# A change to a kernel

A Trainium2 kernel in Tile for eight cores. Each change is traced through the code before it is run; then its result is given, and at the end why.

## The inputs

From the reference program:

~~~python
kernel_name = 'mk_audio_tower_d1_tok_audfeat1024_r4_910d22'
~~~

The reference program's inputs, by name, type and shape, before any split over the cores:

~~~text
x: bfloat16 [32, 250, 256]
L0_tok_ln_gamma: bfloat16 [512]
L0_tok_ln_beta: bfloat16 [512]
L0_tok_W: bfloat16 [256, 512]
L0_tok_b: bfloat16 [256]
L0_attn_W_q: bfloat16 [256, 256]
L0_attn_W_k: bfloat16 [256, 256]
L0_attn_W_v: bfloat16 [256, 256]
L0_attn_b_q: bfloat16 [256]
L0_attn_b_k: bfloat16 [256]
L0_attn_b_v: bfloat16 [256]
L0_ffn_shared_up: bfloat16 [1024, 256]
L0_ffn_shared_gate: bfloat16 [1024, 256]
L0_ffn_shared_down: bfloat16 [256, 1024]
L0_ffn_routed_up: bfloat16 [7, 1024, 256]
L0_ffn_routed_gate: bfloat16 [7, 1024, 256]
L0_ffn_routed_down: bfloat16 [7, 256, 1024]
L0_ffn_router_w: bfloat16 [7, 256]
~~~

## The kernel

This version passes the check below.

~~~python
from concourse import bass, mybir
from concourse.dve_ops import TENSOR_TENSOR_REDUCE
from concourse.masks import make_identity
F32 = mybir.dt.float32
BF = mybir.dt.bfloat16
F16 = mybir.dt.float16
I32 = mybir.dt.int32
ACT = mybir.ActivationFunctionType
ALU = mybir.AluOpType
AX = mybir.AxisListType
CORES = ("core_a", "core_b", "hbm")
NB, T, D, FI, E, DFF = 4, 125, 256, 512, 7, 1024
TOK = NB * T
SL = 2 * TOK
GROUP = [list(range(8))]
GROUPS = [[7], [0, 1], [2, 3, 4], [5, 6]]
def input_shard_spec():
    return {
        "x": (CORES, None, None),
        "L0_ffn_shared_gate": (CORES, None),
        "L0_ffn_shared_up": (CORES, None),
        "L0_ffn_shared_down": (None, CORES),
        "L0_ffn_routed_gate": (None, CORES, None),
        "L0_ffn_routed_up": (None, CORES, None),
        "L0_ffn_routed_down": (None, None, CORES),
    }
def two(ap):
    return ap.rearrange("p (j t) -> p j t", j=2)
def kernel(tc, ins, outs):
    nc = tc.nc
    with (
        tc.sbuf_pool(name="const", bufs=1) as cp,
        tc.sbuf_pool(name="work", bufs=2) as wp,
        tc.psum_pool(name="psum", bufs=1) as pp,
    ):
        k = Kernel(tc, nc, ins, outs[0], cp, wp, pp)
        with tc.manual_schedule(engines={nc.tensor.engine, nc.scalar.engine, nc.vector.engine, nc.gpsimd.engine}):
            with tc.sbuf_pool(name="early", bufs=1) as ep:
                k.front(ep)
            with tc.sbuf_pool(name="late", bufs=1, reuse_waits="tile") as lp:
                k.ffn(lp)
class Kernel:
    def __init__(self, tc, nc, ins, out, cp, wp, pp):
        self.tc, self.nc, self.ins, self.out = tc, nc, ins, out
        self.cp, self.wp, self.pp = cp, wp, pp
    def bank(self, shape, dt, tag="g"):
        return self.pp.tile(shape, dt, name=tag, tag=tag, bufs=4 if tag == "g" else 2)
    def front(self, ep):
        nc, ins, cp, wp, tc = self.nc, self.ins, self.cp, self.wp, self.tc
        zero = ep.tile([128, 512], BF, name="zero")
        nc.vector.memset(zero[:], 0.0)
        xt = ep.tile([T, NB, FI], BF, name="xt")
        wtok = ep.tile([128, 2, FI], BF, name="wtok")
        for b in range(NB):
            nc.sync.dma_start(out=xt[:, b, :], in_=ins["x"][b].rearrange("(t r) c -> t (r c)", r=2))
        gb = cp.tile([8, 128], BF, name="gb")
        rows = cp.tile([16, 128], BF, name="rows")
        nc.scalar.dma_start(out=gb[0:4, :], in_=ins["L0_tok_ln_gamma"].rearrange("(c p) -> c p", p=128))
        nc.scalar.dma_start(out=gb[4:8, :], in_=ins["L0_tok_ln_beta"].rearrange("(c p) -> c p", p=128))
        nc.scalar.dma_start(out=wtok[:], in_=ins["L0_tok_W"].rearrange("(k p) f -> p k f", p=128))
        nc.scalar.preload_act_table_set("natural_log_exp_and_others")
        ident = self.ident = cp.tile([128, 128], BF, name="ident")
        make_identity(nc, ident[:])
        eps = cp.tile([128, 1], F32, name="eps")
        nc.gpsimd.memset(eps[:], 1e-5)
        ones = cp.tile([1, 128], BF, name="ones")
        nc.gpsimd.memset(ones[:], 1.0)
        btok = cp.tile([1, D], BF, name="btok")
        nc.gpsimd.dma_start(out=btok[:], in_=ins["L0_tok_b"].rearrange("(o d) -> o d", o=1))
        nc.gpsimd.dma_start(out=rows[0:2, :], in_=ins["L0_attn_b_q"].rearrange("(c p) -> c p", p=128))
        nc.gpsimd.dma_start(out=rows[2:16, :], in_=ins["L0_ffn_router_w"].rearrange("e (c p) -> (e c) p", p=128))
        bv = cp.tile([T, D], BF, name="bv")
        nc.gpsimd.dma_start(out=bv[:], in_=ins["L0_attn_b_v"].rearrange("(o d) -> o d", o=1).broadcast_to([T, D]))
        wq = ep.tile([128, 2, D], BF, name="wq")
        wk = ep.tile([128, 2, D], BF, name="wk")
        wv = ep.tile([128, 2, D], BF, name="wv")
        gn = ep.tile([128, 8, D], BF, name="gn")
        un = ep.tile([128, 8, D], BF, name="un")
        dn = ep.tile([128, 2, 8, 128], BF, name="dn")
        nc.sync.dma_start(out=gn[:, 7, :], in_=ins["L0_ffn_shared_gate"][:, :])
        nc.sync.dma_start(out=un[:, 7, :], in_=ins["L0_ffn_shared_up"][:, :])
        nc.sync.dma_start(out=dn[:, :, 7, :], in_=ins["L0_ffn_shared_down"].rearrange("(k p) f -> p k f", p=128))
        nc.sync.dma_start(out=wq[:], in_=ins["L0_attn_W_q"].rearrange("(k p) f -> p k f", p=128))
        nc.sync.dma_start(out=wk[:], in_=ins["L0_attn_W_k"].rearrange("(k p) f -> p k f", p=128))
        nc.sync.dma_start(out=wv[:], in_=ins["L0_attn_W_v"].rearrange("(k p) f -> p k f", p=128))
        for a, b in ((0, 2), (2, 7)):
            nc.sync.dma_start(out=gn[:, a:b, :], in_=ins["L0_ffn_routed_gate"][a:b].rearrange("e p h -> p e h"))
            nc.sync.dma_start(out=un[:, a:b, :], in_=ins["L0_ffn_routed_up"][a:b].rearrange("e p h -> p e h"))
            for k in range(2):
                nc.sync.dma_start(out=dn[:, k, a:b, :], in_=ins["L0_ffn_routed_down"][a:b, k * 128:(k + 1) * 128, :].rearrange("e p f -> p e f"))
        mine = self.mine = [ep.tile([128, len(g), 768], BF, name=f"mine{i}") for i, g in enumerate(GROUPS)]
        full = self.full = [cp.tile([128, 8, len(g), 768], BF, name=f"full{i}") for i, g in enumerate(GROUPS)]
        self.w = {e: full[i][:, :, j, :] for i, g in enumerate(GROUPS) for j, e in enumerate(g)}
        self.nw = 0
        def warm(n):
            junk = self.pp.tile([128, 512], F32, name="junk", tag=f"acc{self.nw % 2}")
            self.nw += 1
            for _ in range(n):
                nc.tensor.matmul(junk[:], zero[:, 0:128], zero[:], start=True, stop=True)
        halves = []
        def wtrans(e):
            i, j = next((i, g.index(e)) for i, g in enumerate(GROUPS) if e in g)
            p = self.pp.tile([128, 768], BF, name="wt", tag=f"acc{self.nw % 2}")
            self.nw += 1
            for k in range(2):
                nc.tensor.transpose(p[:, k * 128:(k + 1) * 128], gn[:, e, k * 128:(k + 1) * 128], ident[:])
            for k in range(2):
                nc.tensor.transpose(p[:, 256 + k * 128:256 + (k + 1) * 128], un[:, e, k * 128:(k + 1) * 128], ident[:])
            for k in range(2):
                nc.tensor.transpose(p[:, 512 + k * 128:512 + (k + 1) * 128], dn[:, k, e, :], ident[:])
            for h in range(2):
                halves.append(lambda h=h: nc.scalar.copy(mine[i][:, j, h * 384:(h + 1) * 384], p[:, h * 384:(h + 1) * 384]))
        def evac(n=1):
            for _ in range(n):
                halves.pop(0)()
        def stats(src, mv, j, name):
            st = wp.tile([T, 6], F32, name=name + "st")
            nc.vector.bn_stats(st[:], src)
            return lambda: nc.vector.bn_aggr(mv[:, j, :], st[:])
        def rsqrt(mv, name):
            r = wp.tile([T, 2], F32, name=name + "rs")
            nc.scalar.activation(r[:], mv[:, :, 1], ACT.Ln, bias=eps[0:T, :])
            nc.scalar.activation(r[:], r[:], ACT.Exp, scale=-0.5)
            return r
        def normalise(dst, src, mv, r, j):
            nc.vector.tensor_scalar(dst, src, mv[:, j, 0:1], r[:, j:j + 1], ALU.subtract, ALU.mult)
        h1 = self.h2 = cp.tile([T, NB, D], F32, name="h1")
        hnT = ep.tile([128, 2, TOK], BF, name="hnT")
        xn = [ep.tile([T, 2, FI], BF, name=f"xn{g}") for g in range(2)]
        hn = [x[:, :, 0:D] for x in xn]
        xnT = [ep.tile([128, 4, 2, T], BF, name=f"xnT{g}") for g in range(2)]
        mv1 = [wp.tile([T, 2, 2], F32, name=f"mv1{g}") for g in range(2)]
        mv2 = [wp.tile([T, 2, 2], F32, name=f"mv2{g}") for g in range(2)]
        mv3 = [wp.tile([T, 2, 2], F32, name=f"mv3{g}") for g in range(2)]
        wtT = ep.tile([128, 4, D], BF, name="wtT")
        wtg = ep.tile([128, 4, D], BF, name="wtg")
        colf = cp.tile([128, 4], F32, name="colf")
        colb = cp.tile([128, 4], BF, name="colb")
        brow = cp.tile([1, D], BF, name="brow")
        S = [slice(2 * g * T, (2 * g + 2) * T) for g in range(2)]
        B2 = [slice(2 * g, 2 * g + 2) for g in range(2)]
        def x_transpose(g, j):
            p = self.bank([128, 4, T + 1], BF)
            for c in range(4):
                nc.tensor.transpose(p[:, c, 0:T], xn[g][:, j, c * 128:(c + 1) * 128], ident[0:T, 0:T])
            return lambda: (nc.scalar.copy if j else nc.vector.tensor_copy)(xnT[g][:, :, j, :], p[:, :, 0:T])
        def project(g, j):
            q = self.bank([T, D], F32)
            for c in range(4):
                nc.tensor.matmul(q[:], xnT[g][:, c, j, :], wtg[:, c, :], start=(c == 0), stop=False)
            nc.tensor.matmul(q[:], ones[:, 0:T], brow[:], start=False, stop=True)
            return lambda: nc.scalar.activation(h1[:, 2 * g + j, :], q[:], ACT.Relu)
        def hn_transpose(g):
            p = self.bank([128, 2, 2, T + 1], BF)
            for c in range(2):
                for j in range(2):
                    nc.tensor.transpose(p[:, c, j, 0:T], hn[g][:, j, c * 128:(c + 1) * 128], ident[0:T, 0:T])
            nc.vector.tensor_copy(hnT[:, :, S[g]].rearrange("p c (j t) -> p c j t", j=2), p[:, :, :, 0:T])
        qT = ep.tile([128, 2, TOK], BF, name="qT")
        kT = ep.tile([128, 2, TOK], BF, name="kT")
        bqs = cp.tile([128, 2], BF, name="bqs")
        rwt = cp.tile([128, 14], BF, name="rwt")
        self.rw = rwt[:].rearrange("p (e c) -> p c e", c=2)
        vt = ep.tile([T, NB, D], BF, name="vt")
        pe = ep.tile([T, NB, T], BF, name="pe")
        peT = ep.tile([T, NB, T], BF, name="peT")
        nmax = cp.tile([T, NB], F32, name="nmax")
        rinv = cp.tile([T, NB], F32, name="rinv")
        onec = cp.tile([128, 1], BF, name="onec")
        nc.gpsimd.memset(onec[:], 1.0)
        hn3 = self.hn3 = cp.tile([T, NB, D], F16, name="hn3")
        hn3T = self.hn3T = cp.tile([128, 2, TOK], BF, name="hn3T")
        ident16 = self.ident16 = cp.tile([128, 128], F16, name="ident16")
        nc.gpsimd.tensor_copy(ident16[:], ident[:])
        def qk(g):
            pk = self.bank([128, 2, 2 * T], F32)
            pq = self.bank([128, 2, 2 * T], F32)
            for p, w in ((pk, wk), (pq, wq)):
                for m in range(2):
                    for k in range(2):
                        nc.tensor.matmul(p[:, m, :], w[:, k, m * 128:(m + 1) * 128], hnT[:, k, S[g]], start=(k == 0), stop=(k == 1))
            nc.scalar.copy(kT[:, :, S[g]], pk[:])
            return lambda: nc.vector.tensor_scalar(qT[:, :, S[g]], pq[:], 0.0625, None, ALU.mult)
        def values(g):
            p = self.bank([T, 2, D], F32, "m")
            for j in range(2):
                b = 2 * g + j
                for k in range(2):
                    nc.tensor.matmul(p[:, j, :], hnT[:, k, b * T:(b + 1) * T], wv[:, k, :], start=(k == 0), stop=(k == 1))
            return lambda: nc.scalar.copy(vt[:, B2[g], :], p[:])
        def scores(g):
            sp = self.bank([T, 2, T], F32)
            for j in range(2):
                b = 2 * g + j
                kb = slice(b * T, (b + 1) * T)
                for k in range(2):
                    nc.tensor.matmul(sp[:, j, :], bqs[:, k:k + 1].broadcast_to([128, T]), kT[:, k, kb], start=(k == 0), stop=False)
                for k in range(2):
                    nc.tensor.matmul(sp[:, j, :], qT[:, k, kb], kT[:, k, kb], start=False, stop=(k == 1))
            return sp
        def rowmax(g, sp):
            nc.vector.tensor_reduce(nmax[:, B2[g]], sp[:], axis=AX.X, op=ALU.max, negate=True)
            for j in range(2):
                b = 2 * g + j
                nc.scalar.activation(pe[:, b, :], sp[:, j, :], ACT.Exp, bias=nmax[:, b:b + 1])
        def probs(g):
            p = self.bank([T, 2, T + 1], BF)
            for j in range(2):
                nc.tensor.transpose(p[:, j, 0:T], pe[:, 2 * g + j, :], ident[0:T, 0:T])
            nc.vector.tensor_copy(peT[:, B2[g], :], p[:, :, 0:T])
        def attend(g):
            z = self.bank([T, 2], F32, "m")
            p = self.bank([T, 2, D], F32)
            for j in range(2):
                nc.tensor.matmul(z[:, j:j + 1], peT[:, 2 * g + j, :], onec[0:T, :], start=True, stop=True)
            for j in range(2):
                b = 2 * g + j
                nc.tensor.matmul(p[:, j, :], peT[:, b, :], vt[:, b, :], start=True, stop=True)
            nc.vector.reciprocal(rinv[:, B2[g]], z[:])
            for j in range(2):
                b = 2 * g + j
                nc.vector.scalar_tensor_tensor(h1[:, b, :], p[:, j, :], rinv[:, b:b + 1], h1[:, b, :], ALU.mult, ALU.add)
        def stats3(g):
            fs = [stats(h1[:, 2 * g + j, :], mv3[g], j, "c") for j in range(2)]
            for f in fs:
                f()
            return rsqrt(mv3[g], "c")
        def ln3(g, r):
            for j in range(2):
                b = 2 * g + j
                normalise(hn3[:, b, :], h1[:, b, :], mv3[g], r, j)
        def hn3_transpose(g):
            p = self.bank([128, 2, 2, T + 1], F16)
            for j in range(2):
                for c in range(2):
                    nc.tensor.transpose(p[:, c, j, 0:T], hn3[:, 2 * g + j, c * 128:(c + 1) * 128], ident16[0:T, 0:T])
            nc.vector.tensor_copy(hn3T[:, :, S[g]].rearrange("p c (j t) -> p c j t", j=2), p[:, :, :, 0:T])
        gather = tc.collective(replica_groups=GROUP, shared_outs=[f[:] for f in full], sems=len(GROUPS))
        cc = gather.__enter__()
        def send(i):
            cc.remote_dma_broadcast_einops(full[i][:], mine[i][:], remote_sem=cc.sems[i], repeat="R p e f -> S p R e f")
        warm(8)
        rp = self.bank([128, 8], BF, "m")
        nc.tensor.transpose(rp[:], gb[:], ident[0:8, 0:8])
        a0 = stats(xt[:, 0, :], mv1[0], 0, "a")
        a1 = stats(xt[:, 1, :], mv1[0], 1, "a")
        a0()
        a1()
        r = rsqrt(mv1[0], "a")
        a0 = stats(xt[:, 2, :], mv1[1], 0, "a")
        nc.vector.tensor_copy(colf[:], rp[:, 0:4])
        nc.vector.tensor_copy(colb[:], rp[:, 4:8])
        for j in range(2):
            normalise(xn[0][:, j, :], xt[:, j, :], mv1[0], r, j)
        a0()
        for h in range(2):
            p = self.bank([128, 2, D], BF)
            for c in range(2):
                for k in range(2):
                    nc.tensor.transpose(p[:, c, k * 128:(k + 1) * 128], wtok[:, k, (2 * h + c) * 128:(2 * h + c + 1) * 128], ident[:])
            nc.scalar.copy(wtT[:, 2 * h:2 * h + 2, :], p[:])
        a1 = stats(xt[:, 3, :], mv1[1], 1, "a")
        a1()
        t0 = x_transpose(0, 0)
        t1 = x_transpose(0, 1)
        warm(2)
        for c in range(4):
            (nc.vector if c % 2 else nc.gpsimd).tensor_scalar(wtg[:, c, :], wtT[:, c, :], colf[:, c:c + 1], None, ALU.mult)
        t0()
        r = rsqrt(mv1[1], "a")
        t1()
        for j in range(2):
            normalise(xn[1][:, j, :], xt[:, 2 + j, :], mv1[1], r, j)
        bp = self.bank([1, D], F32, "m")
        nc.tensor.matmul(bp[:], ones[:, 0:1], btok[:], start=True, stop=False)
        for c in range(4):
            nc.tensor.matmul(bp[:], colb[:, c:c + 1], wtT[:, c, :], start=False, stop=(c == 3))
        nc.scalar.copy(brow[:], bp[:])
        u0 = project(0, 0)
        u1 = project(0, 1)
        t0 = x_transpose(1, 0)
        t1 = x_transpose(1, 1)
        u0()
        t0()
        u1()
        t1()
        a0 = stats(h1[:, 0, :], mv2[0], 0, "b")
        a1 = stats(h1[:, 1, :], mv2[0], 1, "b")
        a0()
        a1()
        wtrans(7)
        u0 = project(1, 0)
        u1 = project(1, 1)
        r = rsqrt(mv2[0], "b")
        u0()
        u1()
        for j in range(2):
            normalise(hn[0][:, j, :], h1[:, j, :], mv2[0], r, j)
        a0 = stats(h1[:, 2, :], mv2[1], 0, "b")
        a1 = stats(h1[:, 3, :], mv2[1], 1, "b")
        a0()
        a1()
        evac(2)
        send(0)
        wtrans(0)
        rp = self.bank([128, 16], BF, "m")
        nc.tensor.transpose(rp[:], rows[:], ident[0:16, 0:16])
        hn_transpose(0)
        nc.vector.tensor_scalar(bqs[:], rp[:, 0:2], 0.0625, None, ALU.mult)
        nc.vector.tensor_copy(rwt[:], rp[:, 2:16])
        r = rsqrt(mv2[1], "b")
        for j in range(2):
            normalise(hn[1][:, j, :], h1[:, 2 + j, :], mv2[1], r, j)
        evac(1)
        q0 = qk(0)
        q0()
        v0 = values(0)
        hn_transpose(1)
        v0()
        wtrans(1)
        for b in range(NB):
            nc.gpsimd.tensor_add(h1[:, b, :], h1[:, b, :], bv[:])
        sp0 = scores(0)
        rowmax(0, sp0)
        q1 = qk(1)
        q1()
        v1 = values(1)
        evac(1)
        probs(0)
        evac(1)
        sp1 = scores(1)
        rowmax(1, sp1)
        v1()
        evac(1)
        send(1)
        wtrans(2)
        attend(0)
        evac(1)
        wtrans(3)
        probs(1)
        r0 = stats3(0)
        evac(1)
        attend(1)
        wtrans(4)
        evac(1)
        ln3(0, r0)
        r1 = stats3(1)
        evac(1)
        nc.scalar.preload_act_table_set("silu_and_others")
        hn3_transpose(0)
        wtrans(5)
        ln3(1, r1)
        evac(2)
        hn3_transpose(1)
        evac(2)
        self.router()
        wtrans(6)
        evac(2)
        send(2)
        send(3)
        for i in range(len(GROUPS)):
            cc.wait_inc(cc.sems[i], 16, acquire=[full[i][:]])
        gather.__exit__(None, None, None)
    def router(self):
        nc, cp = self.nc, self.cp
        lp = self.bank([T, NB, E], F32, "m")
        for b in range(NB):
            for k in range(2):
                nc.tensor.matmul(lp[:, b, :], self.hn3T[:, k, b * T:(b + 1) * T], self.rw[:, k, :], start=(k == 0), stop=(k == 1))
        iot = cp.tile([T, 2, NB, E], F32, name="iot")
        nc.gpsimd.iota(iot[:], pattern=[[0, 2], [0, NB], [1, E]], base=0, channel_multiplier=0, allow_small_or_imprecise_dtypes=True)
        lg = cp.tile([T, NB, 8], F32, name="lg")
        nc.gpsimd.memset(lg[:, :, E:], -3.0e38)
        nc.vector.tensor_copy(lg[:, :, 0:E], lp[:])
        mx = cp.tile([T, NB, 8], F32, name="mx")
        ix = cp.tile([T, NB, 8], mybir.dt.uint32, name="ix")
        for b in range(NB):
            nc.vector.max(mx[:, b, :], lg[:, b, :])
        for b in range(NB):
            nc.vector.max_index(ix[:, b, :], mx[:, b, :], lg[:, b, :])
        top = ix[:, :, 0:2].rearrange("p b i -> p i b").unsqueeze(3).broadcast_to([T, 2, NB, E])
        oh = self.oh = cp.tile([T, 2, NB, E], F32, name="oh")
        lt = cp.tile([T, 2, NB, E], F32, name="lt")
        mk = self.mk = cp.tile([T, NB, E], BF, name="mk")
        cm = self.cm = cp.tile([T, NB, E], BF, name="cm")
        nc.vector.tensor_tensor(oh[:], iot[:], top, ALU.is_equal)
        nc.vector.tensor_tensor(lt[:], iot[:], top, ALU.is_gt)
        nc.vector.tensor_tensor(mk[:], oh[:, 0], oh[:, 1], ALU.add)
        nc.vector.tensor_tensor(cm[:], lt[:, 0], lt[:, 1], ALU.add)
        ld = self.ld = cp.tile([T, NB, E], F32, name="ld")
        nc.vector.tensor_tensor(ld[:], lg[:, :, 0:E], mx[:, :, 0:1].broadcast_to([T, NB, E]), ALU.subtract)
        self.th = cp.tile([T, NB, E], F32, name="th")
    def slots_pe(self):
        nc = self.nc
        mk, cm = self.mk, self.cm
        sl = self.sl = self.bank([T, NB, E], F32, "m")
        nc.tensor.matmul(sl[:], self.upper[0:T, 0:T], mk[:], start=True, stop=False)
        for b in range(3):
            nc.tensor.matmul(sl[:, b + 1:, :], self.allone[0:T, 0:T], mk[:, b:b + 1, :].broadcast_to([T, 3 - b, E]), start=False, stop=False, skip_group_check=True)
        for b in range(NB):
            nc.tensor.matmul(sl[:], self.allone[0:T, 0:T], cm[:, b:b + 1, :].broadcast_to([T, NB, E]), start=False, stop=(b == 3))
        cn = self.cn = self.bank([T, 2, E], F32, "m")
        for i, src in enumerate((mk, cm)):
            for b in range(NB):
                nc.tensor.matmul(cn[:, i, :], self.allone[0:T, 0:T], src[:, b, :], start=(b == 0), stop=(b == 3))
    def ffn(self, lp):
        tc, nc, cp, wp, pp = self.tc, self.nc, self.cp, self.wp, self.pp
        allone = self.allone = cp.tile([128, 128], BF, name="allone")
        nc.gpsimd.memset(allone[:], 1.0)
        upper = self.upper = cp.tile([128, 128], BF, name="upper")
        nc.gpsimd.affine_select(upper[:], allone[:], pattern=[[1, 128]], compare_op=ALU.is_gt, fill=0.0, base=0, channel_multiplier=-1)
        slots16 = cp.tile([T, SL], F16, name="slots16")
        nc.gpsimd.iota(slots16[:], pattern=[[1, SL]], base=0, channel_multiplier=0, allow_small_or_imprecise_dtypes=True)
        slotid = cp.tile([T, 8], F32, name="slotid")
        nc.gpsimd.iota(slotid[:], pattern=[[T, 8]], base=0, channel_multiplier=1, allow_small_or_imprecise_dtypes=True)
        xg = cp.tile([128, 2, SL + TOK], BF, name="xg")
        nc.gpsimd.memset(xg[:, :, SL:], 0.0)
        yt = [cp.tile([128, 2, TOK], BF, name=f"yt{i}") for i in range(2)]
        for t in yt:
            nc.gpsimd.memset(t[:], 0.0)
        acc = [pp.tile([T, 2, D], F32, name=f"acc{g}", tag=f"acc{g}") for g in range(2)]
        P = cp.tile([T, NB, SL], F16, name="P")
        s12 = cp.tile([T, 2, NB], F32, name="s12")
        cnt = cp.tile([1, 2, 8], I32, name="cnt")
        rng = cp.tile([T, 2, E], F32, name="rng")
        hbufs = [cp.tile([128, 8, TOK], BF, name="hs0"), lp.tile([128, 8, TOK], BF, name="hs1")]
        def slots_dve():
            nc.vector.memset(cnt[:], 1)
            tmp = cp.tile([T, 2, NB, E], F32, name="tmp")
            nc.vector.tensor_tensor(tmp[:], self.oh[:], self.sl[:].unsqueeze(1).broadcast_to([T, 2, NB, E]), ALU.mult)
            nc.vector.reduce_sum(s12[:], tmp[:], axis=AX.X)
            nc.vector.tensor_scalar(cnt[:, 0, 0:E], self.cn[0:1, 0, :], 1.0, None, ALU.max)
            nc.vector.tensor_copy(cnt[:, 1, 0:E], self.cn[0:1, 1, :])
            nc.vector.tensor_copy(rng[:, 0, :], self.cn[:, 1, :])
            nc.vector.tensor_tensor(rng[:, 1, :], self.cn[:, 0, :], rng[:, 0, :], ALU.add)
        pq = [wp.tile([T, TOK], F16, name=f"pq{i}", bufs=1) for i in range(2)]
        def build_p(h, b):
            c = slice(h * TOK, (h + 1) * TOK)
            q = pq[b % 2]
            nc.vector.tensor_scalar(q[:], slots16[:, c], s12[:, 0, b:b + 1], None, ALU.is_equal)
            nc.vector.tensor_scalar(P[:, b, c], slots16[:, c], s12[:, 1, b:b + 1], None, ALU.is_equal)
            if b % 2:
                for x in (b - 1, b):
                    nc.vector.tensor_tensor(P[:, x, c], P[:, x, c], pq[x % 2][:], ALU.add)
        def dispatch(h):
            for d in range(2):
                p = self.bank([128, TOK], F32, "m")
                for b in range(NB):
                    nc.tensor.matmul(p[:], self.hn3[:, b, d * 128:(d + 1) * 128], P[:, b, h * TOK:(h + 1) * TOK], start=(b == 0), stop=(b == 3))
                nc.scalar.copy(xg[:, d, h * TOK:(h + 1) * TOK], p[:])
        w = self.w[7]
        hs = hbufs[0]
        def sgate(r):
            g = self.bank([128, TOK], F32)
            u = self.bank([128, TOK], F32)
            for k in range(2):
                nc.tensor.matmul(g[:], w[:, r, k * 128:(k + 1) * 128], self.hn3T[:, k, :], start=(k == 0), stop=(k == 1))
            for k in range(2):
                nc.tensor.matmul(u[:], w[:, r, 256 + k * 128:256 + (k + 1) * 128], self.hn3T[:, k, :], start=(k == 0), stop=(k == 1))
            s = wp.tile([128, TOK], BF, name="s")
            v = wp.tile([128, TOK], BF, name="v")
            nc.scalar.activation(s[:], g[:], ACT.Silu)
            nc.scalar.copy(v[:], u[:])
            nc.vector.tensor_tensor(hs[:, r, :], s[:], v[:], ALU.mult)
        def sdown(r):
            for b in range(NB):
                nc.tensor.matmul(acc[b // 2][:, b % 2, :], hs[:, r, b * T:(b + 1) * T], w[:, r, 512:768],
                                 start=(r == 0 and b % 2 == 0), stop=False, skip_group_check=True)
        why = "counts and offsets of a 500-token top-2 dispatch, clamped to at least 1 when written"
        def load_regs(eng, row, lo, hi):
            return nc.values_load_multi_w_load_instructions(
                cnt[0:1, row, :], engines=[eng.engine], min_val=lo, max_val=hi, skip_runtime_bounds_check_because=why)[1]
        def widths(eng):
            ns = load_regs(eng, 0, 1, TOK)
            for i in range(0, 8, 4):
                eng.move_shape([eng.shape_register(e) for e in range(i, i + 4)], [[(1, ns[e]), (1, 1), (1, 1), (1, 1)] for e in range(i, i + 4)])
        pieces = [(h, b) for h in range(2) for b in range(NB)]
        for r in range(10):
            if r < 8:
                sgate(r)
            if r == 0:
                nc.scalar.activation(self.th[:], self.ld[:], ACT.Tanh, scale=0.5)
            if r == 1:
                self.slots_pe()
                slots_dve()
            if r >= 1 and pieces:
                build_p(*pieces.pop(0))
            if r == 4:
                widths(nc.tensor)
            if r == 5:
                widths(nc.scalar)
            if r == 6:
                dispatch(0)
            if r >= 2:
                sdown(r - 2)
        widths(nc.vector)
        offv = load_regs(nc.vector, 1, 0, SL)
        def dyn(eng, e, ap):
            return ap.shape_from_register(eng.shape_register(e))
        W = cp.tile([T, NB, E], F16, name="W")
        ws = cp.tile([T, 8], F32, name="ws")
        em = cp.tile([T, 8, E], F32, name="em")
        def weight_ops():
            v = nc.vector
            ex = cp.tile([T, NB, E], F32, name="ex")
            den = cp.tile([T, NB, E], F32, name="den")
            zs = cp.tile([T, NB], F32, name="zs")
            ts = cp.tile([T, NB], F32, name="ts")
            em2 = cp.tile([T, 8, E], F32, name="em2")
            sid = slotid[:].unsqueeze(2).broadcast_to([T, 8, E])
            return [
                lambda: v.tensor_scalar(den[:], self.th[:], -1.0, 1.0, ALU.mult, ALU.add),
                lambda: v.reciprocal(den[:], den[:]),
                lambda: v.scalar_tensor_tensor(ex[:], self.th[:], 1.0, den[:], ALU.add, ALU.mult),
                lambda: v.reduce_sum(zs[:], ex[:], axis=AX.X),
                lambda: v.tensor_tensor(ex[:], ex[:], self.mk[:], ALU.mult),
                lambda: v.reduce_sum(ts[:], ex[:], axis=AX.X),
                lambda: v.scalar_tensor_tensor(ts[:], zs[:], 1e-9, ts[:], ALU.mult, ALU.add),
                lambda: v.reciprocal(ts[:], ts[:]),
                lambda: v.tensor_tensor(W[:], ex[:], ts[:].unsqueeze(2).broadcast_to([T, NB, E]), ALU.mult),
                lambda: v.tensor_tensor(em[:], sid, rng[:, 0:1, :].broadcast_to([T, 8, E]), ALU.is_ge),
                lambda: v.tensor_tensor(em2[:], sid, rng[:, 1:2, :].broadcast_to([T, 8, E]), ALU.is_lt),
                lambda: v.tensor_tensor(em[:], em[:], em2[:], ALU.mult),
            ]
        def block(s):
            p = self.bank([T, TOK + E], F32)
            for b in range(NB):
                one = P[:, b, s * T:(s + 1) * T]
                nc.tensor.matmul(p[:, b * T:(b + 1) * T], one, self.ident16[0:T, 0:T], start=True, stop=True, skip_group_check=True)
            for b in range(NB):
                one = P[:, b, s * T:(s + 1) * T]
                nc.tensor.matmul(p[:, TOK:], one, W[:, b, :], start=(b == 0), stop=(b == 3), skip_group_check=True)
            nc.scalar.copy(cs[:, s, :], p[:, 0:TOK])
            nc.vector.tensor_tensor(em[:, s, :], p[:, TOK:], em[:, s, :], ALU.mult)
            nc.vector.reduce_sum(ws[:, s:s + 1], em[:, s, :], axis=AX.X)
        ya = lp.tile([128, 2, SL + TOK], BF, name="ya")
        ys = lp.tile([T, 8, D], BF, name="ys")
        cs = lp.tile([T, 8, TOK], BF, name="cs")
        xes, hss, ms = {}, {}, {}
        def fetch(e):
            xes[e] = wp.tile([128, 2, TOK], BF, name="xe")
            nc.vector.tensor_copy(xes[e][:], xg[:, :, 0:TOK] if e == 0 else xg[:, :, bass.ds(offv[e], TOK)])
        def rgate(e, r):
            pe = lambda ap: dyn(nc.tensor, e, ap)
            w, x = self.w[e], xes[e]
            if r == 0:
                hss[e] = hbufs[(e + 1) % 2]
            g = self.bank([128, TOK], F32)
            u = self.bank([128, TOK], F32)
            for k in range(2):
                nc.tensor.matmul(pe(g[:]), w[:, r, k * 128:(k + 1) * 128], pe(x[:, k, :]), start=(k == 0), stop=(k == 1))
            for k in range(2):
                nc.tensor.matmul(pe(u[:]), w[:, r, 256 + k * 128:256 + (k + 1) * 128], pe(x[:, k, :]), start=(k == 0), stop=(k == 1))
            s = wp.tile([128, TOK], BF, name="s")
            nc.scalar.activation(dyn(nc.scalar, e, s[:]), dyn(nc.scalar, e, g[:]), ACT.Silu)
            dv = lambda ap: dyn(nc.vector, e, ap)
            nc.vector.custom_op(TENSOR_TENSOR_REDUCE, out=dv(hss[e][:, r, :]), in0=dv(u[:]), in1=dv(s[:]), s0=0.0, s1=1.0)
        def rdown(e, r):
            pe = lambda ap: dyn(nc.tensor, e, ap)
            w = self.w[e]
            if r == 0:
                ms[e] = [self.bank([128, TOK], F32, "m") for c in range(2)]
            for c in range(2):
                nc.tensor.matmul(pe(ms[e][c][:]), w[:, r, 512 + c * 128:512 + (c + 1) * 128], pe(hss[e][:, r, :]), start=(r == 0), stop=(r == 7))
            if r == 7:
                y = yt[e % 2]
                for c in range(2):
                    nc.scalar.activation(dyn(nc.scalar, e, y[:, c, :]), dyn(nc.scalar, e, ms[e][c][:]), ACT.Copy)
                nc.vector.tensor_copy(ya[:, :, bass.ds(offv[e], TOK)], y[:])
        def slots_major(s):
            p = self.bank([T, D], BF)
            for c in range(2):
                nc.tensor.transpose(p[:, c * 128:(c + 1) * 128], ya[:, c, s * T:(s + 1) * T], self.ident[:])
            if s % 2:
                nc.vector.tensor_scalar(ys[:, s, :], p[:], ws[:, s:s + 1], None, ALU.mult)
            else:
                nc.scalar.activation(ys[:, s, :], p[:], ACT.Copy, scale=ws[:, s:s + 1])
        fetch(0)
        dispatch(1)
        pending = []
        wops = weight_ops()
        when = [(2, 1), (2, 4), (2, 7), (3, 2), (3, 5), (4, 1), (4, 4), (4, 7)]
        for e in range(E):
            for r in range(8):
                rgate(e, r)
                if (e, r) == (0, 2):
                    fetch(1)
                if r == 2 and 1 <= e < E - 1:
                    fetch(e + 1)
                if wops:
                    wops.pop(0)()
                if (e, r) in when:
                    block(when.index((e, r)))
                if e == 6 and r >= 4:
                    slots_major(r - 4)
                pending.append((e, r))
                while len(pending) > (3 if pending[0][1] == 0 else 2):
                    rdown(*pending.pop(0))
        for x in pending:
            rdown(*x)
        def add_block(b, s):
            nc.tensor.matmul(acc[b // 2][:, b % 2, :], cs[:, s, b * T:(b + 1) * T], ys[:, s, :], start=False, stop=(s == 7), skip_group_check=True)
        for s in range(4):
            for b in range(NB):
                add_block(b, s)
        for s in range(4, 8):
            slots_major(s)
        fin = [lp.tile([T, 2, D], BF, name=f"fin{g}") for g in range(2)]
        allf = [lp.tile([T, 8, 2, D], BF, name=f"allf{g}") for g in range(2)]
        for g in range(2):
            for s in range(4, 8):
                for j in range(2):
                    add_block(2 * g + j, s)
            nc.vector.tensor_tensor(fin[g][:], acc[g][:], self.h2[:, 2 * g:2 * g + 2, :], ALU.add)
        with tc.collective(replica_groups=GROUP, shared_outs=[a[:] for a in allf], sems=2) as cc:
            for g in range(2):
                cc.remote_dma_broadcast_einops(allf[g][:], fin[g][:], remote_sem=cc.sems[g], repeat="R p b f -> S p R b f")
            for g in range(2):
                cc.wait_inc(cc.sems[g], 16, acquire=[allf[g][:]])
        o = self.out.rearrange("(r g b) t d -> g t r b d", r=8, g=2)
        for g in range(2):
            for r in range(8):
                (nc.sync if r % 2 else nc.scalar).dma_start(out=o[g][:, r], in_=allf[g][:, r])
~~~

## The check

Each version is built for the chip and then run in the instruction-level simulator with its race detector on. The run must end, and the outputs must be finite and agree with the reference within bounds. A version can fail by a data race, a semaphore race, a deadlock, NaN or inf, wrong values, a read of memory that it has not written, or a refusal by the build. The simulator fills memory that was never written with NaN and refuses most reads of bytes that still belong to an earlier tile. Tile gives a tile its slot at its first write; tiles of one tag take their slots in the order in which the code first writes them, while other ready work may be reordered; a deadlock over slots is found when the kernel is built.

## Change 1, to the kernel above

~~~diff
--- before.py
+++ after.py
@@ -448,6 +448,12 @@
                 for b in range(NB):
                     nc.tensor.matmul(p[:], self.hn3[:, b, d * 128:(d + 1) * 128], P[:, b, h * TOK:(h + 1) * TOK], start=(b == 0), stop=(b == 3))
                 nc.scalar.copy(xg[:, d, h * TOK:(h + 1) * TOK], p[:])
+        ring = []
+        def next_bank(shape, dt):
+            ring.append(0)
+            i = (len(ring) - 1) % 6
+            return self.bank(shape, dt) if i < 4 or self.last else pp.tile(shape, dt, name="ga", tag=f"acc{i - 4}")
+        self.last = False
         w = self.w[7]
         hs = hbufs[0]
         def sgate(r):
@@ -465,7 +471,7 @@
         def sdown(r):
             for b in range(NB):
                 nc.tensor.matmul(acc[b // 2][:, b % 2, :], hs[:, r, b * T:(b + 1) * T], w[:, r, 512:768],
-                                 start=(r == 0 and b % 2 == 0), stop=False, skip_group_check=True)
+                                 start=(r == 0 and b % 2 == 0), stop=(r == 7), skip_group_check=True)
         why = "counts and offsets of a 500-token top-2 dispatch, clamped to at least 1 when written"
         def load_regs(eng, row, lo, hi):
             return nc.values_load_multi_w_load_instructions(
@@ -475,7 +481,7 @@
             for i in range(0, 8, 4):
                 eng.move_shape([eng.shape_register(e) for e in range(i, i + 4)], [[(1, ns[e]), (1, 1), (1, 1), (1, 1)] for e in range(i, i + 4)])
         pieces = [(h, b) for h in range(2) for b in range(NB)]
-        for r in range(10):
+        for r in range(9):
             if r < 8:
                 sgate(r)
             if r == 0:
@@ -491,10 +497,11 @@
                 widths(nc.scalar)
             if r == 6:
                 dispatch(0)
-            if r >= 2:
+            if r == 7:
+                widths(nc.vector)
+                offv = load_regs(nc.vector, 1, 0, SL)
+            if 2 <= r < 8:
                 sdown(r - 2)
-        widths(nc.vector)
-        offv = load_regs(nc.vector, 1, 0, SL)
         def dyn(eng, e, ap):
             return ap.shape_from_register(eng.shape_register(e))
         W = cp.tile([T, NB, E], F16, name="W")
@@ -523,7 +530,7 @@
                 lambda: v.tensor_tensor(em[:], em[:], em2[:], ALU.mult),
             ]
         def block(s):
-            p = self.bank([T, TOK + E], F32)
+            p = next_bank([T, TOK + E], F32)
             for b in range(NB):
                 one = P[:, b, s * T:(s + 1) * T]
                 nc.tensor.matmul(p[:, b * T:(b + 1) * T], one, self.ident16[0:T, 0:T], start=True, stop=True, skip_group_check=True)
@@ -531,8 +538,9 @@
                 one = P[:, b, s * T:(s + 1) * T]
                 nc.tensor.matmul(p[:, TOK:], one, W[:, b, :], start=(b == 0), stop=(b == 3), skip_group_check=True)
             nc.scalar.copy(cs[:, s, :], p[:, 0:TOK])
-            nc.vector.tensor_tensor(em[:, s, :], p[:, TOK:], em[:, s, :], ALU.mult)
-            nc.vector.reduce_sum(ws[:, s:s + 1], em[:, s, :], axis=AX.X)
+            wops.append(lambda: nc.vector.tensor_tensor(em[:, s, :], p[:, TOK:], em[:, s, :], ALU.mult))
+            if s == 7:
+                wops.append(lambda: nc.vector.reduce_sum(ws[:], em[:], axis=AX.X))
         ya = lp.tile([128, 2, SL + TOK], BF, name="ya")
         ys = lp.tile([T, 8, D], BF, name="ys")
         cs = lp.tile([T, 8, TOK], BF, name="cs")
@@ -545,8 +553,8 @@
             w, x = self.w[e], xes[e]
             if r == 0:
                 hss[e] = hbufs[(e + 1) % 2]
-            g = self.bank([128, TOK], F32)
-            u = self.bank([128, TOK], F32)
+            g = next_bank([128, TOK], F32)
+            u = next_bank([128, TOK], F32)
             for k in range(2):
                 nc.tensor.matmul(pe(g[:]), w[:, r, k * 128:(k + 1) * 128], pe(x[:, k, :]), start=(k == 0), stop=(k == 1))
             for k in range(2):
@@ -575,19 +583,26 @@
                 nc.vector.tensor_scalar(ys[:, s, :], p[:], ws[:, s:s + 1], None, ALU.mult)
             else:
                 nc.scalar.activation(ys[:, s, :], p[:], ACT.Copy, scale=ws[:, s:s + 1])
-        fetch(0)
-        dispatch(1)
         pending = []
         wops = weight_ops()
         when = [(2, 1), (2, 4), (2, 7), (3, 2), (3, 5), (4, 1), (4, 4), (4, 7)]
+        fetch(0)
         for e in range(E):
+            self.last = e == E - 1
             for r in range(8):
                 rgate(e, r)
-                if (e, r) == (0, 2):
+                if e == 0 and r < 2:
+                    sdown(6 + r)
+                    if r == 1:
+                        for g in range(2):
+                            nc.vector.tensor_tensor(self.h2[:, 2 * g:2 * g + 2, :], acc[g][:], self.h2[:, 2 * g:2 * g + 2, :], ALU.add)
+                if (e, r) == (0, 4):
+                    dispatch(1)
+                if (e, r) == (0, 6):
                     fetch(1)
                 if r == 2 and 1 <= e < E - 1:
                     fetch(e + 1)
-                if wops:
+                if wops and e:
                     wops.pop(0)()
                 if (e, r) in when:
                     block(when.index((e, r)))
@@ -599,7 +614,8 @@
         for x in pending:
             rdown(*x)
         def add_block(b, s):
-            nc.tensor.matmul(acc[b // 2][:, b % 2, :], cs[:, s, b * T:(b + 1) * T], ys[:, s, :], start=False, stop=(s == 7), skip_group_check=True)
+            nc.tensor.matmul(acc[b // 2][:, b % 2, :], cs[:, s, b * T:(b + 1) * T], ys[:, s, :], start=(s == 0 and b % 2 == 0), stop=(s == 7), skip_group_check=True)
+        acc = [pp.tile([T, 2, D], F32, name=f"sum{g}", tag=f"acc{g}") for g in range(2)]
         for s in range(4):
             for b in range(NB):
                 add_block(b, s)
~~~

### Trace

1. Hunks in the diff's order.
 - New `next_bank`: a six-step ring, four steps on tag `g`, one on `acc0`, one on `acc1`; `self.last` forces `g`.
 - `sdown`: `stop=(r == 7)`.
 - Prologue loop 10 -> 9 trips; `widths(nc.vector)` and `offv` move to r == 7; `sdown` runs only for 2 <= r < 8.
 - `block`: bank from the ring; the `em` multiply is queued in `wops`, and one reduction follows s == 7.
 - `rgate`: `g` and `u` come from the ring.
 - Main loop: `sdown(6)` and `sdown(7)` at e = 0, then `acc` is folded into `self.h2`; `dispatch(1)` moves to (0, 4), `fetch(1)` to (0, 6); `wops` pop only for e >= 1.
 - `add_block`: new `start`; `acc` is rebound to `sum0` and `sum1`.

2. PSUM capacity. `bufs=4 if tag == "g" else 2` gives g four banks and m two; `acc0` and `acc1` have one each from `bufs=1`: eight banks. `[T, 507]` fp32 is 2028 bytes, `[128, 500]` is 2000 and `[T, 2, 256]` is 2048. All fit one bank.

3. Shared-expert down projection. Prologue r = 2..7 calls `sdown(0)` to `sdown(5)`; the last trip, r = 8, does no sgate and no sdown, only the eighth `build_p` piece (pieces start at r = 1). Then (0, 0) calls `sdown(6)` and (0, 1) `sdown(7)`, which closes all four regions. All eight r are covered once. `hs` is `hbufs[0]`; expert 0 uses `hbufs[1]`, and expert 1 first writes `hbufs[0]` long afterwards.

4. Do the ring's acc banks collide with the open accumulation? Ring indices at e = 0: r = 0 takes 0, 1; r = 1 takes 2, 3; r = 2 takes 4, 5, which are `acc0` and `acc1`. The two VectorE adds into `self.h2` are issued at (0, 1), before `rgate(0, 2)`, and need only matmuls already ahead in the PE stream. The old tile can be released, so this closes.

5. Register loads at r = 7: `cnt` is written by `slots_dve` at r = 1, and the vector shape registers are first used in `rgate(0, 0)`. `offv` is first used by `fetch(1)`. Each has its value in time.

6. `wops`: twelve base operations. e = 1 pops indices 0..7; (2, 0) pops 8, which writes `W`; (2, 1) pops 9, then `block(0)` reads `W`. (2, 2) and (2, 3) pop 10 and 11, completing `em`; (2, 4) pops block 0's multiply. Block 7 at (4, 7) queues its multiply and the reduction, popped at (5, 0) and (5, 1). `slots_major` first reads `ws` at (6, 4). Every value is written first.

7. Does block 0's late read jam its bank? It has ring index 36, tag g. Indices 37..40 go to r = 2, 3, and 41, 42 to `rgate(2, 4)`; 42 is the fourth g tile after it, issued ahead of the multiply. With strict rotation this would wait on block 0; with a free pool, tile 37, whose ACT reader was issued at (2, 2), supplies the slot. Allocation is described as from a free pool, so this is a risk, not a finding. Blocks 1..7 are read one trip later, only two ring steps on; block 4 (index 64) sits on `acc0`, whose next user is index 70, at (4, 0).

8. Where does the moved `dispatch(1)` find its m banks? It allocates `p = self.bank([128, TOK], F32, "m")` twice. The other holder is `ms[e] = [self.bank([128, TOK], F32, "m") for c in range(2)]`, two tiles. The `pending` queue decides when that happens:
 - after r = 0, 1, 2 its length is 1, 2, 3, and the limit is 3 while the head is (0, 0);
 - after r = 3 the length is 4 > 3, so `rdown(0, 0)` runs and first writes both `ms[0]` tiles;
 - the head is then (0, 1), the limit 2 and the length 3, so `rdown(0, 1)` runs too.
 At the end of trip (0, 3) both m slots belong to `ms[0]`.

9. When can `ms[0]` be released? It accumulates until `stop=(r == 7)`, and its ScalarE readers are issued inside `rdown(0, 7)`. At (0, 7) the queue reaches length 3 and pops (0, 5); with two entries left, (0, 6) and (0, 7) wait for e = 1. Both slots are therefore held past the whole of expert 0.

10. Trip (0, 4) runs `rgate(0, 4)`, then `dispatch(1)`, then the append and `rdown(0, 2)`. The first matmul of `dispatch(1)` is a first write of a third m tile with two slots. Its slot needs `ms[0]` free; that needs `rdown(0, 2)` to `rdown(0, 7)`, which come later on TensorE.

11. Could TensorE run the later rdowns first? `tc.manual_schedule(engines={nc.tensor.engine, ...})` covers TensorE, ScalarE, VectorE and GpSimd, so the written order stands. The Trainium skill's TensorE page also says that MATMULs start and complete in program order and only LDWEIGHTS are pulled ahead. In the old order `dispatch(1)` stood before the loop, its two m tiles drained by ScalarE copies before `ms[0]`. Now the wait closes on itself: dispatch matmul -> release of `ms[0]` -> `rdown(0, 7)` -> behind the dispatch matmul. `ms` cannot slip to another bank, since the tag is given literally as "m" and the ring serves only `block` and `rgate`.

12. Remaining places. `fetch(1)` at (0, 6) follows `dispatch(1)` in the text, so its dynamic read of `xg` would have data. The final `sum` tiles start with `s == 0 and b % 2 == 0`; the first half's start clears the bank's bits and the second half overwrites where they are clear, matching the Trainium skill's PSUM page on `first_mm`. `self.last` keeps expert 6 off the acc tags. `self.h2` holds the folded shared result before `fin` reads it.

13. Ranking: the cycle over tag m at (0, 4) is independent of data and timing and is met when slots are assigned at build. The block 0 question in step 7 is later and only possible. The forecast is a slot deadlock: `dispatch(1)` asks for an m bank while `ms[0]` holds both and can finish only behind it.

Verdict before the run: it deadlocks (chance of passing: 4 in 100).

### Result

The version deadlocked.

~~~text
concourse.bass_interp.DeadlockException: Deadlock detected!
Tile m_954 (needed by I-955, InstMatmult from kernel.py::449) is waiting for a slot of tag 'm' (without tag= or offset=, a tile's tag is its name) of pool 'psum' (bufs=2); all of that tag's slots are held by m_939, m_940.
If the tiles on a line above must be live at the same time, raise bufs= for their tag or give some of them another tag.
Core 0, ins I-956, InstMatmult from kernel.py::449 deadlocked waiting for instruction I-955, InstMatmult from kernel.py::449 to start in instruction I-956
Core 0, ins I-957, InstMatmult from kernel.py::449 deadlocked waiting for instruction I-956, InstMatmult from kernel.py::449 to start in instruction I-957
Core 0, ins I-959, InstTensorCopy from kernel.py::450 deadlocked waiting for instruction I-958, InstMatmult from kernel.py::449 to complete in instruction I-959
Core 0, ins I-963, InstMatmult from kernel.py::449 deadlocked waiting for instruction I-962, InstMatmult from kernels/tile
~~~

## Trying a fix

Steps 8 to 11 found it: m_954, needed by I-955 at line 449, is the first bank of `dispatch(1)`; m_939 and m_940 are `ms[0]`. The message is cut. The repair must place `dispatch(1)` before `rdown(0, 0)` yet inside expert 0; trip (0, 2) does.

~~~diff
--- before.py
+++ after.py
@@ -597,5 +597,5 @@
                         for g in range(2):
                             nc.vector.tensor_tensor(self.h2[:, 2 * g:2 * g + 2, :], acc[g][:], self.h2[:, 2 * g:2 * g + 2, :], ALU.add)
-                if (e, r) == (0, 4):
+                if (e, r) == (0, 2):
                     dispatch(1)
                 if (e, r) == (0, 6):
~~~

At (0, 2) both m banks have been drained of `dispatch(0)`, and all eight `build_p` pieces are issued. The two ScalarE copies then free the banks before `ms[0]` is first written at (0, 3), and `fetch(1)` still follows. The remaining risk is block 0: four g tiles later, its bank awaits a multiply issued after `rgate(2, 4)`. A free pool can reuse tile 37's bank; strict rotation would deadlock. The message's account of held slots favours the pool. Chance of passing: 84 in 100.

The patched version passed the check.

The run confirms that `dispatch(1)` at (0, 2) breaks the slot cycle and that no other fault stops the check; the patched version was not run on a chip. The patch cures the fault for the check and gives up two trips of the delay. "The repair must place `dispatch(1)` before `rdown(0, 0)`" is too strong: banks of a tag other than `m`, if free at that point, could also break the cycle.

## Why change 1 failed

A slot is freed only after its tile's last access, which is how Tile releases tiles. Under `manual_schedule` TensorE keeps the written order, so a first write must not wait for a tile whose remaining accesses depend on matmuls behind it. In the original kernel `dispatch(1)` stood before the loop, ahead of every `rdown`, and its ScalarE copies drained both banks.

On a chip. The build stops while the instructions are being ordered, so no program exists and nothing reaches a chip.

The trace in hindsight. The forecast was right. Steps 8 to 11 hold and decided it: the `pending` count, the two slots of tag `m` and the kept TensorE order.

Step 7 left a doubt that rested on how slots are picked. In the patched version block 0 still has ring index 36, and index 42 is still first written in `rgate(2, 4)`, ahead of the queued multiply. That version passed, so a slot freed earlier does serve that tile and the doubt closes.

To carry over. When a block that allocates tiles is moved under a manual schedule, count which tiles of its tags are already live at the new place, and whether enough of them can reach their last access without an instruction that must wait behind the moved block.
